# A change to a kernel

A Trainium2 kernel in raw Bass. Each change is traced through the code before it is run; then its result is given, and at the end why.

## The inputs

From the reference program:

~~~python
kernel_name = 'mk_cond_resid_d2_seqx_r4_aac9f7'
~~~

The reference program's inputs, by name, type and shape:

~~~text
x: float32 [8, 512, 256]
cond_256: float32 [8, 64]
L0_cond_Wqkv: float32 [768, 256]
L0_cond_bqkv: float32 [768]
L0_cond_Wout: float32 [256, 256]
L0_cond_bout: float32 [256]
L0_cond_Wc1: float32 [256, 320]
L0_cond_bc1: float32 [256]
L0_cond_Wc2: float32 [16, 256]
L0_cond_bc2: float32 [16]
L0_cond_We1: float32 [256, 64]
L0_cond_be1: float32 [256]
L0_cond_We2: float32 [256, 256]
L0_cond_be2: float32 [256]
L0_cond_ln_g: float32 [256]
L0_cond_ln_b: float32 [256]
L1_cond_rms_w: float32 [256]
L1_cond_wg_W: float32 [256, 8]
L1_cond_wg_b: float32 [8]
L1_cond_gg_W: float32 [64, 8]
L1_cond_gg_b: float32 [8]
L1_cond_W1: float32 [8, 256, 512]
L1_cond_b1: float32 [8, 512]
L1_cond_W2: float32 [8, 512, 512]
L1_cond_b2: float32 [8, 512]
L1_cond_W3: float32 [8, 512, 256]
L1_cond_b3: float32 [8, 256]
~~~

## The kernel

This version passes the check below. Parts that the changes do not touch are left out, as marked.

~~~python
from contextlib import ExitStack
import numpy as np
import concourse.bass as bass
from concourse import mybir
P = 128
B, S, E = 8, 512, 256
H, HD = 16, 16
CD = 64
NX, M = 8, 512
T = B * S
ET = E // P
TT = S // P
# ... lines 13 to 19 stand in the diff
RING = 3
TS = 256
TILES_MAX = 2 * T // TS + NX
# ... lines 23 to 28 stand in the diff
ACT = mybir.ActivationFunctionType
# ... lines 30 to 36 stand in the diff
    "ln_g": [B, E], "ln_b": [B, E], "pe": [P, ET, S], "ident": [P, P],
    "rms_w": [P, ET], "wg": [P, ET, NX], "gate_b": [P, 2, NX], "gg": [CD, NX],
# ... lines 39 to 64 stand in the diff
        expert = sb("expert", [P, TILES_MAX + 2], I32)
        route(nc, banks, dram, w, x1, gbias, wgr, split, top, slots, expert, xs)
        experts(nc, banks, w, split, expert, xs, ys)
        combine(nc, x1, top, slots, ys, out)
def setup(nc, dram, banks, w, x1, fa, cbias, gbias, wgr):
    with ExitStack() as own:
        def sb(name, shape, dt=F32):
            return own.enter_context(nc.sbuf_tensor(name, shape, dt))
        loaded = own.enter_context(nc.semaphore("loaded"))
        x_loaded = own.enter_context(nc.semaphore("x_loaded"))
# ... lines 75 to 80 stand in the diff
        sq = sb("sq", [B, E])
        fpT = sb("fpT", [P, ET, B])
# ... lines 83 to 86 left out
        def _(sp):
            sp.dma_start(x1[:, :, :], dram["x"]).then_inc(x_loaded, 16)
            for n, t in w.items():
                sp.dma_start(t[tuple(slice(None) for _ in t.shape)], dram[n]).then_inc(loaded, 16)
        @block.gpsimd
        def _(pool):
            pool.wait_ge(loaded, 16 * len(w))
            pool.wait_ge(x_loaded, 16)
# ... lines 95 to 97 left out
        def _(pe):
            pe.wait_ge(loaded, 16 * len(w))
            for m in range(ET):
                nc.tensor.matmul(banks[0][:, m * B:(m + 1) * B], w["we1"][:, m * P:(m + 1) * P], w["cT"][:, :],
                                 start=(m == 0), stop=True, skip_group_check=True)
                nc.tensor.matmul(banks[2][:, m * B:(m + 1) * B], w["wc1c"][:, m * P:(m + 1) * P], w["cT"][:, :],
                                 start=(m == 0), stop=True, skip_group_check=True).then_inc(pe_done, 1)
            pe.wait_ge(dve_done, 1)
            for b in range(B):
                last = nc.tensor.matmul(banks[3][:, b * NX:(b + 1) * NX], crep[:, b, :], w["gg"][:, :],
                                        start=(b == 0), stop=True, skip_group_check=True)
# ... lines 109 to 111 left out
                last = nc.tensor.matmul(banks[4][0:B, 0:E], e1[:, k, :], w["we2"][:, k, :], start=(k == 0), stop=(k == ET - 1))
# ... lines 113 to 115 left out
                last = nc.tensor.transpose(banks[5][:, k * B:(k + 1) * B], fp[:, k * P:(k + 1) * P], w["ident"][0:B, 0:B])
# ... lines 117 to 123 left out
                last = nc.tensor.transpose(banks[7][:, t * B:(t + 1) * B], lg[:, t * P:(t + 1) * P], w["ident"][0:B, 0:B])
            last.then_inc(pe_done, 1)
        @block.scalar
        def _(act):
            act.wait_ge(loaded, 16 * len(w))
            act.wait_ge(pe_done, 2)
            for m in range(ET):
                nc.scalar.activation(e1[:, m, :], banks[0][:, m * B:(m + 1) * B], ACT.Relu,
                                     bias=w["be1"][:, m:m + 1]).then_inc(act_done, 1)
            for m in range(ET):
                nc.scalar.activation(cbias[:, m, :], banks[2][:, m * B:(m + 1) * B], ACT.Identity,
                                     bias=w["bc1"][:, m:m + 1])
# ... lines 136 to 141 left out
        def _(dve):
# ... lines 143 to 148 left out
            chain(nc.vector.tensor_copy(crep[:, :, :], w["cT"][:, :, None].to_broadcast([CD, B, P])))
            for k in range(ET):
                last = nc.vector.tensor_scalar(wgr[:, k, :], w["wg"][:, k, :], w["rms_w"][:, k:k + 1], None, ALU.mult)
# ... lines 152 to 156 left out
            chain(nc.vector.tensor_tensor(gb, gb, w["gate_b"][:, 1:2, :].to_broadcast([P, B, NX]), ALU.add))
            dve.wait_ge(pe_done, 4)
            chain(nc.vector.tensor_tensor(fp[:, :], banks[4][0:B, 0:E], w["be2"][:, :], ALU.add))
# ... lines 160 to 171 left out
            chain(nc.vector.scalar_tensor_tensor(fp[:, :], fp[:, :], st[:, 4:5], w["ln_g"][:, :],
                                                 ALU.mult, ALU.mult))
            chain(nc.vector.tensor_tensor(fp[:, :], fp[:, :], w["ln_b"][:, :], ALU.add))
# ... lines 175 to 179 left out
            chain(nc.vector.reciprocal(st[:, 7:8], st[:, 6:7]))
            chain(nc.vector.tensor_scalar(lg[:, :], lg[:, :], st[:, 7:8], COUPLING, ALU.mult, ALU.mult))
# ... lines 182 to 213 stand in the diff
def misc_base(kind, b):
    return len(FIRST) if kind == "first" else len(FIRST) + len(kept("first")) + (b - 1) * len(ORDER)
def misc_use(kind, b, task):
    return misc_base(kind, b) + kept(kind).index(task)
TAIL_BASE = misc_base("last", B - 1) + len(kept("last"))
def lead_block(kind, b, g, jt):
    at = g * TT + jt + LEAD
    if at < SLOTS:
        return b, at
    return None if kind == "last" else (b + 1, at - SLOTS)
def after(engine, semaphore, count):
# ... lines 225 to 246 stand in the diff
        z = sb("z", [P, TT, H])
        ez = sb("ez", [P, TT, H])
        coh = sb("coh", [P, TT, H])
        div = sb("div", [P, TT, G])
        rdiv = sb("rdiv", [P, TT, G])
        att = sb("att", [P, TT, E])
        attT = sb("attT", [P, ET, S])
# ... lines 254 to 294 stand in the diff
                if n >= RING:
# ... lines 296 to 316 stand in the diff
                    pe.wait_ge(out_copied, b * NG + g)
                for h in range(G):
# ... lines 319 to 338 stand in the diff
                    for t in range(TT):
                        for e in range(ET):
# ... lines 341 to 343 left out
                elif what == "vs":
                    for t in range(TT):
# ... lines 346 to 363 stand in the diff
                            r = slice((2 * i + t) * P, (2 * i + t + 1) * P)
                            last = nc.tensor.matmul(misc[:, t * E:(t + 1) * E], attT[:, e, r], w["wo"][:, e, :],
# ... lines 366 to 435 stand in the diff
                            act.wait_ge(b_ready, b * TILES + n + 1)
# ... lines 437 to 444 stand in the diff
            def reduce_block(b, at):
                g, it = at // TT, at % TT
# ... lines 447 to 468 stand in the diff
                    dve.wait_ge(link, n + 1)
                    nc.vector.tensor_scalar(z[:, :, :], z[:, :, :], -88.0, None, ALU.max).then_inc(z_ready, 1)
                    nc.vector.tensor_copy(facur[:, :], fa[:, :, bass.ds(b, 1)].rearrange("p t b -> p (t b)"))\
                        .then_inc(misc_read, 1)
                    return n + 1
                elif what == "vs":
                    nc.vector.tensor_copy(vsum[:, :], misc[:, 0:E]).then_inc(misc_read, 1)
                elif what == "at":
                    nc.vector.tensor_copy(attT[:, i, :], misc[:, :]).then_inc(misc_read, 1)
                elif what == "op":
                    rows = x1[:, bass.ds((b - 1) * TT + 2 * i, 2), :].rearrange("p t e -> p (t e)")
                    nc.vector.tensor_tensor(rows, misc[:, :], rows, ALU.add).then_inc(misc_read, 1)
                elif what == "ot":
# ... lines 482 to 488 stand in the diff
                    dve.wait_ge(link, n + 2)
                    dst = att[:, :, i * G * HD:(i + 1) * G * HD].rearrange("p t (h d) -> p t h d", h=G)
                    scaled = nc.vector.tensor_tensor(dst, o[:, :, :, 0:HD],
                                                     rdiv[:, :, :, None].to_broadcast([P, TT, G, HD]), ALU.mult)
                    if i < NG - 1:
                        scaled.then_inc(misc_read, 1)
# ... lines 495 to 497 left out
                    for t in range(TT):
                        last = nc.vector.scalar_tensor_tensor(att[:, t, :], vsum[:, :], facur[:, t:t + 1],
                                                              att[:, t, :], ALU.mult, ALU.add)
# ... lines 501 to 521 stand in the diff
                        if (g, jt) == (1, 0):
                            dve.wait_ge(ez_ready, b + 1)
                            nc.vector.tensor_scalar(coh[:, :, :], ez[:, :, :], 1e-8 / KEEP, (1.0 + 1e-8) / KEEP,
                                                    ALU.mult, ALU.add).then_inc(link, 1)
# ... lines 526 to 532 stand in the diff
            batches(dve, body)
            copy_out(B * NG - 1)
# ... lines 535 to 537 left out
def route(nc, banks, dram, w, x1, gbias, wgr, split, top, slots, expert, xs):
# ... lines 539 to 543 left out
    with ExitStack() as own:
        def sb(name, shape, dt=F32):
# ... lines 546 to 551 stand in the diff
        ssq = sb("ssq", [P, NT])
        root = sb("root", [P, NT])
# ... lines 554 to 558 left out
        both = sb("both", [P, NT, NX])
# ... lines 560 to 566 left out
        raw_in = [sem(f"raw_in{i}") for i in range(2)]
        hi_done, lo_done = sem("hi_done"), sem("lo_done")
        turned, copied, gated = sem("turned"), sem("copied"), sem("gated")
        squares = sem("squares")
        act_done, pe_done, link = sem("route_act"), sem("route_pe"), sem("route_link")
        ones_set, sorted_, placed, scattered = sem("ones_set"), sem("sorted"), sem("placed"), sem("scattered")
        logits, below, sums = banks[2], banks[3], banks[4]
        block = own.enter_context(nc.Block())
        def column(t, at):
# ... lines 576 to 581 stand in the diff
                sp.dma_start(raw[:, n % 2, :], column(dram[name], at)).then_inc(raw_in[n % 2], 16)
        @block.tensor
        def _(pe):
# ... lines 585 to 590 left out
            for t in range(NT):
                if t >= 2:
                    pe.wait_ge(copied, t - 1)
                for e in range(ET):
                    last = nc.tensor.transpose(banks[t % 2][:, e * P:(e + 1) * P], x1[:, t, e * P:(e + 1) * P],
                                               w["ident"][:, :])
                last.then_inc(turned, 1)
# ... lines 598 to 603 stand in the diff
            nc.tensor.matmul(below[:, 0:NT * NX], w["tri"][:, :], marks, start=True, stop=True)
            nc.tensor.matmul(sums[:, 0:NT * NX], ones[:, :], marks, start=True, stop=True).then_inc(pe_done, 1)
        @block.scalar
        def _(act):
            def square(t):
                after(act, squares, t)
                nc.scalar.activation(junk[:, :], x1[:, bass.ds(t, 1), :].rearrange("p a f -> p (a f)"),
                                     ACT.Square, accum_out=ssq[:, bass.ds(t, 1)]).then_inc(squares, 1)
# ... lines 612 to 618 left out
            for n, (name, at) in enumerate(chunks):
                act.wait_ge(raw_in[n % 2], 16 * (n // 2 + 1))
                nc.scalar.activation(column(split[name][0], at), raw[:, n % 2, :], ACT.Copy, scale=WSCALE).then_inc(hi_done, 1)
        @block.vector
        def _(dve):
# ... lines 624 to 633 left out
            for t in range(NT):
                dve.wait_ge(turned, t + 1)
                if t >= 2:
                    dve.wait_ge(gated, t - 1)
                V.tensor_copy(x1T[:, t % 2, :, :].rearrange("p e n -> p (e n)"), banks[t % 2][:, 0:E]).then_inc(copied, 1)
# ... lines 639 to 652 left out
            chain(V.tensor_tensor(g2[:, :, :], gate[:, :, :], over_experts(tmp), ALU.subtract))
            dve.wait_ge(act_done, 2)
# ... lines 655 to 660 stand in the diff
                chain(V.tensor_tensor(key[:, :, :], src[:, :, :], over_experts(top[:, i, :]), ALU.is_lt))
                chain(V.scalar_tensor_tensor(key[:, :, :], key[:, :, :], float(NX), each_expert(w["count"]),
                                             ALU.mult, ALU.add))
                chain(V.tensor_reduce(tmp[:, :], key[:, :, :], X, ALU.min))
                chain(V.tensor_tensor(hot[i][:, :, :], each_expert(w["count"]), over_experts(tmp), ALU.is_equal))
                if i == 0:
                    chain(V.scalar_tensor_tensor(g2[:, :, :], hot[0][:, :, :], -2.0, gate[:, :, :], ALU.mult, ALU.add))
                    src = g2
            V.tensor_tensor(both[:, :, :], hot[0][:, :, :], hot[1][:, :, :], ALU.add).then_inc(sorted_, 1)
# ... lines 670 to 672 left out
            cur, step = 0, 1
            while step < NT:
# ... lines 675 to 677 left out
                cur, step = 1 - cur, 2 * step
# ... lines 679 to 690 left out
            chain(V.tensor_scalar(expert[:, :], w["count"][:, :], float(NX - 1), None, ALU.min))
# ... lines 692 to 708 left out
        def _(pool):
# ... lines 710 to 716 left out
def experts(nc, banks, w, split, expert, xs, ys):
    MT = M // P
    SUB = TS // P
    with ExitStack() as own:
        def sb(name, shape, dt=F32):
            return own.enter_context(nc.sbuf_tensor(name, shape, dt))
        def sem(name):
            return own.enter_context(nc.semaphore(name))
# ... lines 725 to 730 left out
        x_in, turned, x_hi, x_lo = sem("xt_in"), sem("xt_turned"), sem("x_hi"), sem("x_lo")
# ... lines 732 to 738 left out
        bias = [w["b1"], w["b2"]]
# ... lines 740 to 751 left out
            def body(i):
                sp.wait_ge(turned, i + 2)
                load(i + 2)
                sp.wait_ge(y_done, i + 1)
                sp.dma_start(ys[bass.ds(i * TS, TS), :].rearrange("(s p) e -> p s e", p=P), y[:, :, :]).then_inc(y_out, 16)
# ... lines 757 to 760 left out
            def turn(i):
                pe.wait_ge(x_in, (i + 1) * 16)
                after(pe, x_lo, i)
                for e in range(ET):
                    for s in range(SUB):
                        last = nc.tensor.transpose(t_bank[:, (e * SUB + s) * P:(e * SUB + s + 1) * P],
                                                   x[:, s, e * P:(e + 1) * P], w["ident"][:, :])
                last.then_inc(turned, 1)
# ... lines 769 to 805 left out
            def body(i):
                e = expert_of(i)
                e_next = expert_of(i + 1)
                hidden(1, i, e)
                hidden(0, i + 1, e_next)
                turn(i + 2)
                final(i, e)
# ... lines 813 to 830 left out
            def body(i):
                take_hidden(1, i)
                take_hidden(0, i + 1)
                take_turned(i + 2)
            turns(act, body)
        @block.vector
        def _(dve):
# ... lines 838 to 847 left out
            def take_final(i):
# ... lines 849 to 851 left out
                for s in range(SUB):
                    last = nc.vector.scalar_tensor_tensor(y[:, s, :], y_bank[:, s * E:(s + 1) * E], 1.0 / WSCALE,
# ... lines 854 to 859 left out
            def body(i):
                take_hidden(1, i)
                take_hidden(0, i + 1)
                take_turned(i + 2)
                take_final(i)
            turns(dve, body)
        @block.gpsimd
        def _(pool):
# ... lines 868 to 873 left out
            def body(i):
                take_hidden(1, i)
                take_hidden(0, i + 1)
            turns(pool, body)
def combine(nc, x1, top, slots, ys, out):
    NT, RINGS = T // P, 4
    with ExitStack() as own:
        def sem(name):
            return own.enter_context(nc.semaphore(name))
# ... lines 883 to 888 left out
        def _(pool):
# ... lines 890 to 897 left out
        def _(dve):
            for t in range(NT):
# ... lines 900 to 903 left out
                nc.vector.scalar_tensor_tensor(x1[:, t, :], g[:, 1, t % RINGS, :], top[:, 1, t:t + 1],
                                               part[:, t % RINGS, :], ALU.mult, ALU.add).then_inc(added, 1)
        @block.sync
        def _(sp):
            for c in range(NT // TT):
                sp.wait_ge(added, (c + 1) * TT)
                sp.dma_start(out[:, c * TT:(c + 1) * TT, :], x1[:, c * TT:(c + 1) * TT, :]).then_inc(stored, 16)
            sp.wait_ge(stored, 16 * (NT // TT))
def kernel(**inputs):
# ... lines 913 to 916 left out
    dram = {}
    for n, shape in INPUTS.items():
        assert list(arrays[n].shape) == shape, n
        dram[n] = nc.dram_tensor("in_" + n, shape, F32, kind="ExternalInput").ap()
# ... lines 921 to 924 left out
def layout(i):
    def cols(a):
        return np.asarray(a).reshape(-1, P).T
    def rows(a):
        a = np.asarray(a)
# ... lines 930 to 951 stand in the diff
        "wc2": rows(np.asarray(i["L0_cond_Wc2"]).T), "bc2": rep(i["L0_cond_bc2"]),
# ... lines 953 to 970 left out
~~~

## The check

Each version is built for the chip and then run in the instruction-level simulator with its race detector on. The run must end, and the outputs must be finite and agree with the reference within bounds. A version can fail by a data race, a semaphore race, a deadlock, NaN or inf, wrong values, a read of memory that it has not written, or a refusal by the build. The simulator fills memory that was never written with NaN and refuses most reads of bytes that still belong to an earlier tile.

## Change 1, to the kernel above

~~~diff
--- before.py
+++ after.py
@@ -13,7 +13,11 @@
 G = 4
 NG = H // G
 HW = 32
-SHIFT = HD
+SUM = HD
+Q_PARTS = (0, 1, 2, 0, 1, 0)
+K_PARTS = (0, 0, 0, 1, 1, 2)
+STACK = HD * len(Q_PARTS)
+SHIFTS = 2
 COUPLING = 0.3 * 0.7
 KEEP = 1.0 - COUPLING
 SCALE = 1.0 / float(HD) ** 0.5
@@ -23,6 +27,7 @@
 WSCALE = 16.0
 F32 = mybir.dt.float32
 F16 = mybir.dt.float16
+BF16 = mybir.dt.bfloat16
 I32 = mybir.dt.int32
 F32R = mybir.dt.float32r
 ALU = mybir.AluOpType
@@ -30,7 +35,7 @@
 X = mybir.AxisListType.X
 INPUTS = {
     "xT": [P, ET, T], "x": [P, T // P, E],
-    "wq": [P, ET, NG * P], "wk": [P, ET, NG * P], "bq": [P, NG], "bk": [P, NG],
+    "wq": [P, ET, E], "wk": [P, ET, E], "bq": [P, ET], "bk": [P, ET],
     "wv": [P, ET, E], "bv": [P, E], "wo": [P, ET, E], "bo": [P, E],
     "wc1x": [P, ET, E], "wc1c": [CD, E], "bc1": [P, ET], "wc2": [P, ET, H], "bc2": [P, H],
     "cT": [CD, B], "we1": [CD, E], "be1": [P, ET], "we2": [P, ET, E], "be2": [B, E],
@@ -39,26 +44,30 @@
     "w1": [P, NX, ET, M], "b1": [P, NX, M // P], "w2": [P, NX, M // P, M], "b2": [P, NX, M // P],
     "w3": [P, NX, M // P, E], "b3": [P, NX, E], "tri": [P, P], "count": [P, TILES_MAX + 2],
 }
-KEPT_ON_CHIP = ("rms_w", "gate_b", "b1", "b2", "b3", "ident", "tri", "count")
+FOR_SETUP = ("wc1c", "bc1", "cT", "we1", "be1", "we2", "be2", "ln_g", "ln_b", "pe", "rms_w", "wg", "gate_b", "gg")
+FOR_ATTENTION = ("wq", "wk", "bq", "bk", "wv", "bv", "wo", "bo", "wc1x", "wc2", "bc2")
+FOR_EXPERTS = ("b1", "b2", "b3", "tri", "count")
 def program(nc, dram, out, dbg=None):
     with ExitStack() as ctx:
         def sb(name, shape, dt=F32):
             return ctx.enter_context(nc.sbuf_tensor(name, shape, dt))
         banks = [ctx.enter_context(nc.psum_tensor(f"bank{i}", [P, 512], F32)) for i in range(8)]
-        w = {n: sb("w_" + n, INPUTS[n]) for n in KEPT_ON_CHIP}
+        w = {"ident": sb("w_ident", [P, P])}
         x1 = sb("x1", [P, T // P, E])
         gbias = sb("gbias", [P, B, NX])
         wgr = sb("wgr", [P, ET, NX])
         xs = nc.dram_tensor("xs", [(TILES_MAX + 2) * TS, E], F32).ap()
+        parts_dram = nc.dram_tensor("parts_dram", [3, 2 * E, S], BF16).ap()
         ys = nc.dram_tensor("ys", [TILES_MAX * TS, E], F32).ap()
         with ExitStack() as own:
-            for n, shape in INPUTS.items():
-                if n not in KEPT_ON_CHIP + ("xT", "x", "w1", "w2", "w3"):
-                    w[n] = own.enter_context(nc.sbuf_tensor("w_" + n, shape, F32))
+            for n in FOR_ATTENTION:
+                w[n] = own.enter_context(nc.sbuf_tensor("w_" + n, INPUTS[n], F32))
             fa = own.enter_context(nc.sbuf_tensor("fa", [P, TT, B], F32))
             cbias = own.enter_context(nc.sbuf_tensor("cbias", [P, ET, B], F32))
             setup(nc, dram, banks, w, x1, fa, cbias, gbias, wgr)
-            attention(nc, banks, dram, w, x1, fa, cbias, xs)
+            attention(nc, banks, dram, w, x1, fa, cbias, xs, parts_dram)
+        for n in FOR_EXPERTS:
+            w[n] = sb("w_" + n, INPUTS[n])
         split = {n: (sb(n + "_hi", INPUTS[n], F16), sb(n + "_lo", INPUTS[n], F16)) for n in ("w1", "w2", "w3")}
         top = sb("top", [P, 2, T // P])
         slots = sb("slots", [P, 2, T // P], I32)
@@ -75,6 +84,7 @@
         pe_done = own.enter_context(nc.semaphore("setup_pe"))
         dve_done = own.enter_context(nc.semaphore("setup_dve"))
         act_done = own.enter_context(nc.semaphore("setup_act"))
+        w = dict(w, **{n: sb("w_" + n, INPUTS[n]) for n in FOR_SETUP})
         crep = sb("crep", [CD, B, P])
         e1 = sb("e1", [P, ET, B])
         fp = sb("fp", [B, E])
@@ -182,32 +192,32 @@
             dve.wait_ge(pe_done, 7)
             chain(nc.vector.tensor_copy(fa[:, :, :], banks[7][:, 0:TT * B].rearrange("p (t b) -> p t b", t=TT)))
 PLAN = {
-    (0, 0): [("q", 3), ("k", 3)],
-    (0, 1): [("v", 3), ("c1", 0)],
-    (0, 2): [("ot", 3), ("c1", 1)],
-    (0, 3): [("mt", 1), ("coh", 0)],
+    (0, 0): [("pj", 0), ("pj", 1)],
+    (0, 1): [("mt", 1), ("v", 3)],
+    (0, 2): [("ot", 3), ("pj", 2)],
+    (0, 3): [("coh", 0), ("pj", 3)],
     (1, 0): [("at", 0), ("vs", 0)],
-    (1, 1): [("q", 0), ("k", 0)],
-    (1, 2): [("ot", 0), ("v", 0)],
-    (1, 3): [("mt", 2), ("at", 1)],
-    (2, 0): [("q", 1), ("k", 1)],
-    (2, 1): [("v", 1), ("op", 0)],
+    (1, 1): [("mt", 2), ("v", 0)],
+    (1, 2): [("ot", 0), ("c1", 0)],
+    (1, 3): [("at", 1), ("c1", 1)],
+    (2, 0): [("op", 0)],
+    (2, 1): [("mt", 3), ("v", 1)],
     (2, 2): [("ot", 1), ("op", 1)],
-    (2, 3): [("mt", 3)],
-    (3, 0): [("q", 2), ("k", 2)],
-    (3, 1): [("v", 2)],
+    (2, 3): [],
+    (3, 0): [],
+    (3, 1): [("mt", 0), ("v", 2)],
     (3, 2): [("ot", 2)],
-    (3, 3): [("mt", 0)],
+    (3, 3): [],
 }
 LAST_WORK = [("ot", 3), ("at", 0), ("at", 1), ("op", 0), ("op", 1)]
-NEXT_WORK = [(c, g) for g in range(NG - 1) for c in "qkv"] + [("mt", 0)]
+NEXT_WORK = [("pj", i) for i in range(4)] + [("c1", 0), ("c1", 1)] + [("v", g) for g in range(NG - 1)] + [("mt", 0)]
 FIRST, TAIL = NEXT_WORK, LAST_WORK
-ON_ACT = ("q", "k", "c1")
 ORDER = [task for step in range(NG) for slot in range(TT) for task in PLAN[step, slot]]
-LEAD = 6
+LEAD = 2 * TT
 TILES = NG * TT * G
 SLOTS = NG * TT
 LINKS = 2 * NG + 3
+READS = 16 * 2 * len(Q_PARTS)
 def kept(kind):
     left_out = {"first": LAST_WORK, "mid": [], "last": NEXT_WORK}[kind]
     return [task for task in ORDER if task not in left_out]
@@ -225,22 +235,27 @@
     if not (isinstance(count, int) and count == 0):
         engine.wait_ge(semaphore, count)
 def batches(engine, body):
-    body("first", 0)
-    with engine.Fori(1, B - 1) as b:
-        body("mid", b)
-    body("last", B - 1)
-def attention(nc, banks, dram, w, x1, fa, cbias, xs):
+    body("first", 0, 0)
+    with engine.Fori(0, (B - 2) // 2) as pair:
+        body("mid", 2 * pair + 1, 1)
+        body("mid", 2 * pair + 2, 0)
+    body("last", B - 1, 1)
+def attention(nc, banks, dram, w, x1, fa, cbias, xs, parts_dram):
     with ExitStack() as own:
         def sb(name, shape, dt=F32):
             return own.enter_context(nc.sbuf_tensor(name, shape, dt))
         def sem(name):
             return own.enter_context(nc.semaphore(name))
-        xT = sb("xT", [P, ET, S])
-        q = sb("q", [P, NG, S])
-        qs = sb("qs", [P, 2, S])
-        k = sb("k", [P, NG, S])
+        xT = sb("xT", [P, 2, ET, S])
+        parts = sb("parts", [P, 3, 2 * ET, S], BF16)
+        rest = sb("rest", [P, 2 * ET, S])
+        q = sb("q", [P, 2, H, S], BF16)
+        k = sb("k", [P, 2, H, S], BF16)
         v = sb("v", [P, TT, NG, G, HW])
-        mx = sb("mx", [P, 2, TT, G, HW])
+        mx = sb("mx", [P, 2, TT, G])
+        mxp = sb("mxp", [P, 2, TT, SHIFTS, G], BF16)
+        shift = sb("shift", [SHIFTS * G, 2, S], BF16)
+        ident = sb("ident16", [P, P], BF16)
         pr = sb("pr", [P, TT, G, S])
         oT = sb("oT", [P, S])
         hT = sb("hT", [P, ET, S])
@@ -254,41 +269,100 @@
         vsum = sb("vsum", [P, E])
         facur = sb("facur", [P, TT])
         ones = sb("ones", [P, P])
-        zeros = sb("zeros", [P, 4 * E])
+        zeros = sb("zeros", [P, 2 * E])
         cleared = sem("cleared")
         xs_cleared = sem("xs_cleared")
-        x_in = sem("x_in")
+        x_in = [sem("x_in0"), sem("x_in1")]
+        first_part = sem("first_part")
+        second_part, parts_done = sem("second_part"), sem("parts_done")
+        parts_out = sem("parts_out")
+        stack_in = sem("stack_in")
         a_ready, a_read = sem("a_ready"), sem("a_read")
         b_ready, b_read = sem("b_ready"), sem("b_read")
+        max_first, mx_split = sem("max_first"), sem("mx_split")
+        shift_in = sem("shift_in")
         slots_free = sem("slots_free")
         out_copied = sem("out_copied")
         misc_ready, misc_read = sem("misc_ready"), sem("misc_read")
         z_ready, ez_ready = sem("z_ready"), sem("ez_ready")
         link = sem("link")
         a_bank, b_bank, pv_bank, misc = banks[0:RING], banks[RING:2 * RING], banks[6], banks[7]
+        turned_shift = misc[0:SHIFTS * G, 0:S // 2].bitcast(BF16)
         block = own.enter_context(nc.Block())
         @block.sync
         def _(sp):
-            sp.dma_start(xT[:, :, :], dram["xT"][:, :, 0:S]).then_inc(x_in, 16)
-            def load_next(kind, b):
-                sp.wait_ge(misc_ready, misc_use(kind, b, ("c1", 1)) + 1)
-                sp.dma_start(xT[:, :, :], dram["xT"][:, :, bass.ds((b + 1) * S, S)]).then_inc(x_in, 16)
-            sp.wait_ge(cleared, 5)
-            for t in range((TILES_MAX + 2) * TS // (4 * P)):
-                sp.dma_start(xs[t * 4 * P:(t + 1) * 4 * P, :].rearrange("(p r) e -> p (r e)", r=4),
+            def load_x(b, par):
+                sp.dma_start(xT[:, par, :, :], dram["xT"][:, :, bass.ds(b * S, S)]).then_inc(x_in[par], 16)
+            def make_stacks(b, par):
+                sp.wait_ge(parts_done, 4 * b + 4)
+                for c in range(3):
+                    sp.dma_start(parts_dram[c].rearrange("(i p) n -> p i n", p=P), parts[:, c, :, :]).then_inc(parts_out, 16)
+                sp.wait_ge(parts_out, 48 * b + 48)
+                for j in range(len(Q_PARTS)):
+                    rows = slice(j * HD, (j + 1) * HD)
+                    for stack, c, first in ((q, Q_PARTS[j], 0), (k, K_PARTS[j], E)):
+                        sp.dma_start(stack[rows, par, :, :], parts_dram[c][first:first + E, :]
+                                     .rearrange("(h d) n -> d h n", d=HD)).then_inc(stack_in, 16)
+            load_x(0, 0)
+            load_x(1, 1)
+            make_stacks(0, 0)
+            sp.wait_ge(cleared, 6)
+            rows = 2 * P
+            for t in range((TILES_MAX + 2) * TS // rows):
+                sp.dma_start(xs[t * rows:(t + 1) * rows, :].rearrange("(p r) e -> p (r e)", r=2),
                              zeros[:, :]).then_inc(xs_cleared, 16)
-            load_next("first", 0)
-            with sp.Fori(1, B - 1) as b:
-                load_next("mid", b)
-            sp.wait_ge(xs_cleared, 16 * ((TILES_MAX + 2) * TS // (4 * P)))
+            def body(kind, b, par):
+                if kind == "last":
+                    return
+                if not (isinstance(b, int) and b == 0):
+                    sp.wait_ge(stack_in, READS * (b + 1))
+                make_stacks(b + 1, 1 - par)
+                sp.wait_ge(stack_in, READS * (b + 2))
+            def load_after(kind, b, par):
+                first = (b + 2) * S if isinstance(b, int) else sp.snap((b + 2) * S)
+                sp.wait_ge(misc_ready, misc_use(kind, b, ("v", 3)) + 1)
+                sp.dma_start(xT[:, par, :, :], dram["xT"][:, :, bass.ds(first, S)]).then_inc(x_in[par], 16)
+            def turn(kind, b, par, more=True):
+                if more:
+                    load_after(kind, b, par)
+                body(kind, b, par)
+            turn("first", 0, 0)
+            with sp.Fori(0, (B - 4) // 2) as pair:
+                turn("mid", 2 * pair + 1, 1)
+                turn("mid", 2 * pair + 2, 0)
+            turn("mid", B - 3, 1)
+            turn("mid", B - 2, 0, more=False)
+            sp.wait_ge(xs_cleared, 16 * ((TILES_MAX + 2) * TS // rows))
         @block.gpsimd
         def _(pool):
+            nc.gpsimd.memset(zeros[:, :], 0.0).then_inc(cleared, 1)
             nc.gpsimd.memset(ones[:, :], 1.0).then_inc(cleared, 1)
-            nc.gpsimd.memset(mx[:, :, :, :, :], 0.0).then_inc(cleared, 1)
-            nc.gpsimd.memset(v[:, :, :, :, SHIFT + 1:HW], 0.0).then_inc(cleared, 1)
-            nc.gpsimd.memset(v[:, :, :, :, SHIFT:SHIFT + 1], 1.0).then_inc(cleared, 1)
+            nc.gpsimd.memset(v[:, :, :, :, SUM + 1:HW], 0.0).then_inc(cleared, 1)
+            nc.gpsimd.memset(v[:, :, :, :, SUM:SUM + 1], 1.0).then_inc(cleared, 1)
+            nc.gpsimd.tensor_copy(ident[:, :], w["ident"][:, :]).then_inc(cleared, 1)
             nc.gpsimd.memset(z[:, :, :], 0.0).then_inc(slots_free, TT)
-            nc.gpsimd.memset(zeros[:, :], 0.0).then_inc(cleared, 1)
+            def split(b):
+                for i in range(4):
+                    pool.wait_ge(misc_read, misc_of_pj(b, i) + 1)
+                    pool.wait_ge(cleared, 5)
+                    nc.gpsimd.tensor_copy(parts[:, 1, i, :], rest[:, i, :]).then_inc(second_part, 1)
+                    pool.wait_ge(second_part, 4 * b + i + 1)
+                    nc.gpsimd.tensor_tensor(parts[:, 2, i, :], rest[:, i, :], parts[:, 1, i, :],
+                                            ALU.subtract).then_inc(parts_done, 1)
+            def misc_of_pj(b, i):
+                if isinstance(b, int) and b == 0:
+                    return FIRST.index(("pj", i))
+                if isinstance(b, int) and b == 1:
+                    return misc_use("first", 0, ("pj", i))
+                return misc_use("mid", b - 1, ("pj", i))
+            split(0)
+            pool.wait_ge(parts_done, 4)
+            nc.gpsimd.memset(k[STACK:STACK + SHIFTS, :, :, :], 1.0).then_inc(cleared, 1)
+            pool.wait_ge(cleared, 6)
+            def body(kind, b, par):
+                if kind != "last":
+                    split(b + 1)
+            batches(pool, body)
         @block.tensor
         def _(pe):
             def bank_free(read, b, n):
@@ -296,21 +370,22 @@
                     pe.wait_ge(read, b * TILES + n - RING + 1)
                 elif not (isinstance(b, int) and b == 0):
                     pe.wait_ge(read, b * TILES)
-            def a_block(b, at):
+            def a_block(b, at, par):
                 g, it = at // TT, at % TT
+                if at == 0:
+                    pe.wait_ge(stack_in, READS * (b + 1))
                 for h in range(G):
                     n = at * G + h
                     bank_free(a_read, b, n)
-                    r = slice(HW * h, HW * h + HW)
-                    nc.tensor.matmul(a_bank[n % RING][:, :], q[r, g, it * P:(it + 1) * P], k[r, g, :],
-                                     start=True, stop=True, tile_position=(HW * h, 0)).then_inc(a_ready, 1)
-            def b_block(b, g, jt):
+                    nc.tensor.matmul(a_bank[n % RING][:, :], q[0:STACK, par, g * G + h, it * P:(it + 1) * P],
+                                     k[0:STACK, par, g * G + h, :], start=True, stop=True).then_inc(a_ready, 1)
+            def b_block(b, g, jt, par):
                 for h in range(G):
                     n = (g * TT + jt) * G + h
                     bank_free(b_read, b, n)
-                    r = slice(HW * h, HW * h + HW)
-                    nc.tensor.matmul(b_bank[n % RING][:, :], k[r, g, jt * P:(jt + 1) * P], qs[r, g % 2, :],
-                                     start=True, stop=True, tile_position=(HW * h, 0)).then_inc(b_ready, 1)
+                    r = slice(0, STACK + SHIFTS)
+                    nc.tensor.matmul(b_bank[n % RING][:, :], k[r, par, g * G + h, jt * P:(jt + 1) * P],
+                                     q[r, par, g * G + h, :], start=True, stop=True).then_inc(b_ready, 1)
             def pv(b, g, jt):
                 pe.wait_ge(b_read, b * TILES + (g * TT + jt + 1) * G)
                 if jt == 0 and not (isinstance(b, int) and b == 0 and g == 0):
@@ -319,20 +394,24 @@
                     last = nc.tensor.matmul(pv_bank[HW * h:HW * h + HW, :], v[:, jt, g, h, :], pr[:, jt, h, :],
                                             start=(jt == 0), stop=(jt == TT - 1), tile_position=(0, HW * h))
                 last.then_inc(slots_free, 1)
-            def product(task, no):
+            def turned(src):
+                for t in range(TT):
+                    last = nc.tensor.transpose(misc[:, t * P:(t + 1) * P], src(t), w["ident"][:, :])
+                return last
+            def product(task, no, par):
                 what, i = task
-                if not (isinstance(no, int) and no == 0):
-                    pe.wait_ge(misc_read, no)
-                if what in ("q", "k", "c1"):
-                    wt = w[{"q": "wq", "k": "wk", "c1": "wc1x"}[what]]
+                after(pe, misc_read, no)
+                if what in ("pj", "c1"):
+                    wt = w["wc1x"] if what == "c1" else w["wq"] if i < ET else w["wk"]
+                    f = i % ET
                     for e in range(ET):
-                        last = nc.tensor.matmul(misc[:, :], wt[:, e, i * P:(i + 1) * P], xT[:, e, :],
+                        last = nc.tensor.matmul(misc[:, :], wt[:, e, f * P:(f + 1) * P], xT[:, par, e, :],
                                                 start=(e == 0), stop=(e == ET - 1))
                 elif what == "v":
                     n = G * HD
                     for t in range(TT):
                         for e in range(ET):
-                            last = nc.tensor.matmul(misc[:, t * n:(t + 1) * n], xT[:, e, t * P:(t + 1) * P],
+                            last = nc.tensor.matmul(misc[:, t * n:(t + 1) * n], xT[:, par, e, t * P:(t + 1) * P],
                                                     w["wv"][:, e, i * n:(i + 1) * n], start=(t == 0 and e == 0),
                                                     stop=(e == ET - 1), skip_group_check=True)
                 elif what == "coh":
@@ -346,18 +425,13 @@
                         last = nc.tensor.matmul(misc[:, 0:E].rearrange("p (g h d) -> p g h d", g=NG, h=G), ones[:, :],
                                                 v[:, t, :, :, 0:HD], start=(t == 0), stop=(t == TT - 1))
                 elif what == "ot":
-                    for t in range(TT):
-                        last = nc.tensor.transpose(misc[:, t * P:(t + 1) * P], oT[:, t * P:(t + 1) * P],
-                                                   w["ident"][:, :])
+                    last = turned(lambda t: oT[:, t * P:(t + 1) * P])
                 elif what == "mt":
                     for t in range(TT):
-                        last = nc.tensor.transpose(misc[:, t * P:(t + 1) * P],
-                                                   mx[:, i % 2, t, :, :].rearrange("p h r -> p (h r)"),
-                                                   w["ident"][:, :])
+                        last = nc.tensor.transpose(turned_shift[:, t * P:(t + 1) * P],
+                                                   mxp[:, i % 2, t, :, :].rearrange("p c h -> p (c h)"), ident[:, :])
                 elif what == "at":
-                    for t in range(TT):
-                        last = nc.tensor.transpose(misc[:, t * P:(t + 1) * P], att[:, t, i * P:(i + 1) * P],
-                                                   w["ident"][:, :])
+                    last = turned(lambda t: att[:, t, i * P:(i + 1) * P])
                 elif what == "op":
                     for t in range(2):
                         for e in range(ET):
@@ -366,70 +440,84 @@
                                                     start=(t == 0 and e == 0), stop=(e == ET - 1),
                                                     skip_group_check=True)
                 last.then_inc(misc_ready, 1)
-            def inputs_ready(task, b):
+            def inputs_ready(task, b, par):
                 what, i = task
-                if task == ("q", 0):
-                    pe.wait_ge(x_in, 16 * (b + 2))
                 if what == "mt":
-                    step = i * TT * G if i > 0 else TILES
-                    pe.wait_ge(a_read, b * TILES + step + TT * G)
+                    pe.wait_ge(mx_split, b * NG + (i if i > 0 else NG) + 1)
                 if what == "ot":
                     pe.wait_ge(out_copied, b * NG + (i + 1 if i < NG - 1 else 0))
-            pe.wait_ge(cleared, 4)
-            pe.wait_ge(x_in, 16)
+            pe.wait_ge(cleared, 5)
+            pe.wait_ge(x_in[0], 16)
             for no, task in enumerate(FIRST):
                 if task == ("mt", 0):
-                    pe.wait_ge(misc_read, no)
                     for at in range(TT):
-                        a_block(0, at)
-                    pe.wait_ge(a_read, TT * G)
-                product(task, no)
+                        a_block(0, at, 0)
+                    pe.wait_ge(mx_split, 1)
+                product(task, no, 0)
             for at in range(TT, LEAD):
-                a_block(0, at)
-            def body(kind, b):
+                a_block(0, at, 0)
+            def body(kind, b, par):
                 for g in range(NG):
                     for jt in range(TT):
                         if jt == 0:
-                            pe.wait_ge(misc_read, misc_use(kind, b, ("mt", g)) + 1 if g else misc_base(kind, b))
-                        b_block(b, g, jt)
+                            pe.wait_ge(shift_in, 32 * (b * NG + g + 1))
+                        if kind == "first" and g == 0 and jt == 0:
+                            pe.wait_ge(cleared, 6)
+                        b_block(b, g, jt, par)
                         lead = lead_block(kind, b, g, jt)
                         if lead is not None:
-                            a_block(*lead)
+                            a_block(*lead, par if g * TT + jt + LEAD < SLOTS else 1 - par)
                         tasks = [t if t in kept(kind) else None for t in PLAN[g, jt]] + [None] * 2
                         for i, task in enumerate(tasks[:2]):
                             if task is not None:
-                                inputs_ready(task, b)
-                                product(task, misc_use(kind, b, task))
+                                if task == ("pj", 0):
+                                    x_loaded(kind, b, par)
+                                else:
+                                    inputs_ready(task, b, par)
+                                product(task, misc_use(kind, b, task), 1 - par if task in NEXT_WORK else par)
                             if i == 0 and (g, jt) == (0, 0):
                                 if kind != "first":
                                     pv(b - 1, NG - 1, TT - 1)
                             elif i == 0:
                                 pv(b, g if jt else g - 1, (jt - 1) % TT)
+            def x_loaded(kind, b, par):
+                pe.wait_ge(x_in[1 - par], (b + 1 + 2 - (1 - par)) * 8)
             batches(pe, body)
             pv(B - 1, NG - 1, TT - 1)
             for n, task in enumerate(TAIL):
-                inputs_ready(task, B)
-                product(task, TAIL_BASE + n)
+                inputs_ready(task, B, 0)
+                product(task, TAIL_BASE + n, 0)
         @block.scalar
         def _(act):
-            def read_misc(task, no, b):
-                what, i = task
+            def hidden_layer(i, no, b):
                 act.wait_ge(misc_ready, no + 1)
-                if what == "c1":
-                    nc.scalar.activation(hT[:, i, :], misc[:, :], ACT.Tanh,
-                                         bias=cbias[:, i, bass.ds(b, 1)]).then_inc(misc_read, 1)
-                else:
-                    nc.scalar.activation((q if what == "q" else k)[:, i, :], misc[:, :], ACT.Identity,
-                                         bias=w["b" + what][:, i:i + 1]).then_inc(misc_read, 1)
+                nc.scalar.activation(hT[:, i, :], misc[:, :], ACT.Tanh,
+                                     bias=cbias[:, i, bass.ds(b, 1)]).then_inc(misc_read, 1)
+            def take_first(i, no, b):
+                act.wait_ge(misc_ready, no + 1)
+                after(act, parts_out, 48 * b)
+                nc.scalar.activation(parts[:, 0, i, :], misc[:, :], ACT.Identity,
+                                     bias=w["bq" if i < ET else "bk"][:, i % ET:i % ET + 1]).then_inc(first_part, 1)
+            def store_shift(no, g, par):
+                act.wait_ge(misc_read, no + 1)
+                for c in range(SHIFTS):
+                    act.dma_start(q[STACK + c:STACK + c + 1, par, g * G:(g + 1) * G, :],
+                                  shift[c * G:(c + 1) * G, g % 2, :]).then_inc(shift_in, 16)
             for no, task in enumerate(FIRST):
-                if task[0] in ON_ACT:
-                    read_misc(task, no, 0)
-            def body(kind, b):
+                if task[0] == "pj":
+                    take_first(task[1], no, 0)
+                if task[0] == "c1":
+                    hidden_layer(task[1], no, 0)
+            store_shift(FIRST.index(("mt", 0)), 0, 0)
+            def body(kind, b, par):
                 for g in range(NG):
                     for jt in range(TT):
                         if (g, jt) == (1, 0):
                             act.wait_ge(z_ready, b + 1)
                             nc.scalar.activation(ez[:, :, :], z[:, :, :], ACT.Exp, scale=-1.0).then_inc(ez_ready, 1)
+                        if jt == 2 and not (kind == "last" and g == NG - 1):
+                            store_shift(misc_use(kind, b, ("mt", (g + 1) % NG)), (g + 1) % NG,
+                                        par if g < NG - 1 else 1 - par)
                         act.wait_ge(slots_free, b * SLOTS + g * TT + jt + 1)
                         for h in range(G):
                             n = (g * TT + jt) * G + h
@@ -437,8 +525,10 @@
                             nc.scalar.activation(pr[:, jt, h, :], b_bank[n % RING][:, :], ACT.Exp,
                                                  scale=SCALE).then_inc(b_read, 1)
                         for task in PLAN[g, jt]:
-                            if task in kept(kind) and task[0] in ON_ACT:
-                                read_misc(task, misc_use(kind, b, task), b)
+                            if task in kept(kind) and task[0] == "pj":
+                                take_first(task[1], misc_use(kind, b, task), b + 1)
+                            if task in kept(kind) and task[0] == "c1":
+                                hidden_layer(task[1], misc_use(kind, b, task), b + 1)
             batches(act, body)
         @block.vector
         def _(dve):
@@ -447,22 +537,36 @@
                 for h in range(G):
                     n = at * G + h
                     dve.wait_ge(a_ready, b * TILES + n + 1)
-                    nc.vector.tensor_reduce(mx[:, g % 2, it, h, SHIFT:SHIFT + 1], a_bank[n % RING][:, :], X,
+                    nc.vector.tensor_reduce(mx[:, g % 2, it, h:h + 1], a_bank[n % RING][:, :], X,
                                             ALU.max).then_inc(a_read, 1)
+            def split_maxima(step, g):
+                dve.wait_ge(a_read, (step + 1) * TT * G)
+                m = mx[:, g % 2, :, :]
+                nc.vector.tensor_scalar(mxp[:, g % 2, :, 0, :], m, -1.0, None, ALU.mult).then_inc(max_first, 1)
+                dve.wait_ge(max_first, step + 1)
+                nc.vector.scalar_tensor_tensor(mxp[:, g % 2, :, 1, :], m, -1.0, mxp[:, g % 2, :, 0, :],
+                                               ALU.mult, ALU.subtract).then_inc(mx_split, 1)
             def copy_out(step):
                 dve.wait_ge(slots_free, (step + 2) * TT)
                 nc.vector.tensor_copy(oT[:, :], pv_bank[:, :]).then_inc(out_copied, 1)
             def read_misc(task, no, b, n):
                 what, i = task
                 dve.wait_ge(misc_ready, no + 1)
-                if what == "v":
+                if what == "pj":
+                    dve.wait_ge(first_part, 4 * (b + 1) + i + 1)
+                    after(dve, parts_done, 4 * (b + 1))
+                    nc.vector.scalar_tensor_tensor(rest[:, i, :], misc[:, :],
+                                                   w["bq" if i < ET else "bk"][:, i % ET:i % ET + 1],
+                                                   parts[:, 0, i, :], ALU.add, ALU.subtract).then_inc(misc_read, 1)
+                elif what == "v":
                     nc.vector.tensor_tensor(
                         v[:, :, i, :, 0:HD], misc[:, 0:TT * G * HD].rearrange("p (t h d) -> p t h d", t=TT, h=G),
                         w["bv"][:, i * G * HD:(i + 1) * G * HD].rearrange("p (h d) -> p h d", h=G)[:, None, :, :]
                         .to_broadcast([P, TT, G, HD]), ALU.add).then_inc(misc_read, 1)
                 elif what == "mt":
-                    nc.vector.tensor_tensor(qs[:, i % 2, :], q[:, i, :], misc[:, :],
-                                            ALU.subtract).then_inc(misc_read, 1)
+                    if not (isinstance(b, int) and b * NG + (i or NG) < 2):
+                        dve.wait_ge(shift_in, 32 * (b * NG + (i or NG) - 1))
+                    nc.vector.tensor_copy(shift[:, i % 2, :], turned_shift).then_inc(misc_read, 1)
                 elif what == "coh":
                     nc.vector.tensor_tensor(z[:, :, :], misc[:, 0:TT * H].rearrange("p (t h) -> p t h", t=TT),
                                             w["bc2"][:, None, :].to_broadcast([P, TT, H]), ALU.add).then_inc(link, 1)
@@ -482,7 +586,7 @@
                     dve.wait_ge(misc_read, no)
                     dve.wait_ge(link, n)
                     o = misc[:, :].rearrange("p (t h r) -> p t h r", t=TT, h=G)
-                    nc.vector.tensor_tensor(div[:, :, :], o[:, :, :, SHIFT], coh[:, :, i * G:(i + 1) * G],
+                    nc.vector.tensor_tensor(div[:, :, :], o[:, :, :, SUM], coh[:, :, i * G:(i + 1) * G],
                                             ALU.mult).then_inc(link, 1)
                     dve.wait_ge(link, n + 1)
                     nc.vector.reciprocal(rdiv[:, :, :], div[:, :, :]).then_inc(link, 1)
@@ -501,21 +605,24 @@
                     last.then_inc(misc_read, 1)
                     return n + 3
                 return n
-            dve.wait_ge(cleared, 4)
+            dve.wait_ge(cleared, 5)
             for no, task in enumerate(FIRST):
                 if task == ("mt", 0):
                     for at in range(TT):
                         reduce_block(0, at)
-                if task[0] not in ON_ACT:
-                    read_misc(task, no, 0, 0)
+                    split_maxima(0, 0)
+                if task[0] != "c1":
+                    read_misc(task, no, -1, 0)
             for at in range(TT, LEAD):
                 reduce_block(0, at)
             def links_before(kind, b):
                 return 0 if kind == "first" else LINKS - 3 + (b - 1) * LINKS
-            def body(kind, b):
+            def body(kind, b, par):
                 n = links_before(kind, b)
                 for g in range(NG):
                     for jt in range(TT):
+                        if jt == 0 and not (kind == "last" and g == NG - 1):
+                            split_maxima(b * NG + g + 1, (g + 1) % NG)
                         lead = lead_block(kind, b, g, jt)
                         if lead is not None:
                             reduce_block(*lead)
@@ -526,7 +633,7 @@
                             n = n + 1
                         tasks = [t if t in kept(kind) else None for t in PLAN[g, jt]] + [None] * 2
                         for i, task in enumerate(tasks[:2]):
-                            if task is not None and task[0] not in ON_ACT:
+                            if task is not None and task[0] != "c1":
                                 n = read_misc(task, misc_use(kind, b, task), b, n)
                             if i == 0 and jt == 0 and not (kind == "first" and g == 0):
                                 copy_out(b * NG + g - 1)
@@ -546,6 +653,7 @@
             return own.enter_context(nc.sbuf_tensor(name, shape, dt))
         def sem(name):
             return own.enter_context(nc.semaphore(name))
+        loaded = sem("inputs_in")
         raw = sb("raw", [P, 2, CHUNK])
         x1T = sb("x1T", [P, 2, ET, P])
         junk = sb("junk", [P, E])
@@ -576,6 +684,8 @@
             return t[:, :, :, :].rearrange("p e k n -> p (e k n)")[:, at:at + CHUNK]
         @block.sync
         def _(sp):
+            for name in FOR_EXPERTS:
+                sp.dma_start(w[name][tuple(slice(None) for _ in INPUTS[name])], dram[name]).then_inc(loaded, 16)
             for n, (name, at) in enumerate(chunks):
                 if n >= 2:
                     sp.wait_ge(lo_done, n - 1)
@@ -598,6 +708,7 @@
                 if t >= 1:
                     gates(t - 1)
             gates(NT - 1)
+            pe.wait_ge(loaded, 16 * len(FOR_EXPERTS))
             pe.wait_ge(ones_set, 1)
             pe.wait_ge(sorted_, 1)
             marks = both[:, :, :].rearrange("p t e -> p (t e)")
@@ -655,6 +766,7 @@
             chain(V.reduce_sum(tmp[:, :], gate[:, :, :], axis=X))
             chain(V.reciprocal(root[:, :], tmp[:, :]))
             chain(V.tensor_tensor(gate[:, :, :], gate[:, :, :], over_experts(root), ALU.mult))
+            dve.wait_ge(loaded, 16 * len(FOR_EXPERTS))
             src = gate
             for i in range(2):
                 chain(V.tensor_reduce(top[:, i, :], src[:, :, :], X, ALU.max))
@@ -930,22 +1042,14 @@
         return a.reshape(-1, P, a.shape[-1]).transpose(1, 0, 2)
     def rep(a, n=P):
         return np.broadcast_to(np.asarray(a), (n, np.asarray(a).shape[-1]))
-    def strips(a):
-        a = np.asarray(a)
-        wide = np.zeros((a.shape[0], H, HW), a.dtype)
-        wide[:, :, 0:HD] = a.reshape(a.shape[0], H, HD)
-        return wide.reshape(a.shape[0], H * HW)
     x = np.asarray(i["x"]).reshape(T, E)
     wqkv, bqkv = np.asarray(i["L0_cond_Wqkv"]), np.asarray(i["L0_cond_bqkv"])
     wc1 = np.asarray(i["L0_cond_Wc1"])
-    bk = strips(bqkv[None, E:2 * E]).reshape(H, HW).copy()
-    bk[:, SHIFT] = 1.0
     rate = np.float32(10000.0) ** np.repeat(np.arange(0, E, 2, dtype=np.float32) / np.float32(E), 2)
     pe = np.sin(np.arange(S, dtype=np.float32)[:, None] / rate[None, :]).astype(np.float32)
     return {
         "xT": rows(x.T), "x": x.reshape(T // P, P, E).transpose(1, 0, 2),
-        "wq": rows(strips(wqkv[0:E].T)), "wk": rows(strips(wqkv[E:2 * E].T)),
-        "bq": cols(strips(bqkv[None, 0:E]).reshape(-1)), "bk": cols(bk.reshape(-1)),
+        "wq": rows(wqkv[0:E].T), "wk": rows(wqkv[E:2 * E].T), "bq": cols(bqkv[0:E]), "bk": cols(bqkv[E:2 * E]),
         "wv": rows(wqkv[2 * E:].T), "bv": rep(bqkv[2 * E:]),
         "wo": rows(np.asarray(i["L0_cond_Wout"]).T), "bo": rep(i["L0_cond_bout"]),
         "wc1x": rows(wc1[:, 0:E].T), "wc1c": wc1[:, E:].T, "bc1": cols(i["L0_cond_bc1"]),
~~~

### Trace

1. Hunks, in order.
- Constants: `SUM`, `Q_PARTS`, `K_PARTS`, `STACK` = 96, `SHIFTS` = 2, `BF16`; `wq`, `wk`, `bq`, `bk` lose their strips.
- `KEPT_ON_CHIP` becomes `FOR_SETUP`, `FOR_ATTENTION`, `FOR_EXPERTS`; `parts_dram` is new.
- `setup` allocates its own inputs.
- `PLAN`, `NEXT_WORK`, `LEAD` = 8 and `READS` = 192 change.
- `batches` runs two batches per trip, with `par`.
- `attention` gets `parts`, `rest`, bf16 `q`/`k`, `mxp`, `shift`, `ident16` and new semaphores; the SP and Pool streams are rewritten.
- PE, ACT and DVE streams follow: `pj` tasks, stacked matmuls, bf16 `mt`, `store_shift`, `split_maxima`.
- `route` loads `FOR_EXPERTS` under `loaded`; `layout` drops `strips`.

2. Space in attention, bytes per partition. Outer: ident 512, `x1` 32768, `gbias` 256, `wgr` 64, attention weights 12496, `fa` 128, `cbias` 64: 46288. Inner: `xT` 8192, `parts` 12288, `rest` 8192, `q` and `k` 65536, `v` 8192, `mx`, `mxp`, `shift`, ident16 2560, `pr` 32768, `oT` 2048, `hT` 4096, small tensors 896, `att` and `attT` 8192, the rest 3600: 156560. The total is 202848. The Trainium skill gives about 208 KiB usable, 212992. It fits with nearly 10 KiB left.

3. Weights by name. Setup reads `we1`, `wc1c`, `gg`, `we2`, `be2` and `ln_g`, all in `FOR_SETUP`; its `w` is rebuilt before `loaded` is counted with `len(w)`. Route reads `count` only after `dve.wait_ge(loaded, 16 * len(FOR_EXPERTS))` in the printed lines, and `tri` after PE's equal wait. Some route lines are left out; nothing printed reads these earlier.

4. Projection chain, batch 0. PE writes `misc` for pj0. ACT waits `misc_ready` 1, writes `parts[:, 0, 0, :]`, raises `first_part` to 1. DVE waits `first_part` 4*(−1+1)+0+1 = 1, then reads `misc` and writes `rest`, raising `misc_read`. So ACT and DVE never touch the bank together, and PE's next product waits on `misc_read`. Pool waits `misc_read` 1, writes part 1, waits `second_part` 1 before reading it, writes part 2 and raises `parts_done`. The Pool read-after-write has its wait.

5. Reuse at batch 1. ACT calls `take_first(..., b + 1)` and waits `parts_out` 48, so the stores from `parts` have landed. DVE waits `parts_done` 4 before overwriting `rest`. Pool's `misc_of_pj(1, i)` is `misc_use("first", 0, ...)`; in the loop `split(b + 1)` uses `misc_use("mid", b, ...)`. Those are the indices PE uses.

6. Does `make_stacks(1, 1)` overwrite `parts_dram` while batch 0's reads are in flight? SP skips the `stack_in` wait for b = 0. It does wait `parts_done` 8; that needs pj tasks of batch 1, issued by PE only after `pe.wait_ge(stack_in, READS * (b + 1))` = 192. All twelve loads have finished by then. For later b the explicit wait stands. DRAM write to read is ordered by `sp.wait_ge(parts_out, 48 * b + 48)`.

7. `xT` and parity. `x_loaded` gives, for b = 0: x_in[1] ≥ 16; b = 1: x_in[0] ≥ 32; b = 2: x_in[1] ≥ 32; b = 3: x_in[0] ≥ 48. Loads are 0, 1, then b + 2 for b = 0..5, ending at batch 7. `load_after` waits for ("v", 3), the last reader of that half: pj, c1 and v0 to v2 of that batch have lower task numbers. SP's loop covers b = 1..4, then 5, then 6 without a load. This agrees.

8. Writing q/k half 1−par while batch b−1's matmuls still read it? The stacks for b+1 follow pj tasks placed after b_block(b,0,0), and the skill says matmuls complete in program order. That orders the writes.

9. Row maxima. With `LEAD` 8, DVE at body (g,0) has reduced groups through g+1; `split_maxima(b*NG+g+1)` waits `a_read` (step+1)*16, which is then reachable. At g = 3 the target is group 0 of the next batch, reduced at (2,0..3). At (g,0) the lead block writes `mx[g % 2]`, last read by the split at (g−1,0); its a_block follows PE's `shift_in` wait, which rests on that split through mt. `mxp` halves return two steps later, after DVE has seen the earlier mt's `misc_ready`.

10. Shift transfer. The mt product writes bf16 transposes into `misc[0:8, 0:256]` viewed as bf16: input, identity and output are all bf16, runs are 128 long and begin on 256 bytes, so the paired-word rule is met. DVE reads PSUM at bf16, legal for reads. mt of step s waits `mx_split` s+1. ACT's `store_shift` waits `misc_read` no+1, then sends two DMAs of 16.

11. Can `shift_in` be met by mixed increments? b_block for step s waits 32*(s+1). The mt for s+1 comes after that wait on PE, so at most one pair is in flight. DVE's wait 32*(s−1) frees the half used two steps before. For s = 0 and 1 it is skipped: both halves are fresh.

12. Store shapes: destination `q[96+c:97+c, par, 4 heads, :]` is [1, 4, 512], source `shift[c*4:(c+1)*4, g % 2, :]` is [4, 512]. The element order is equal and dim 0 of each is the partition. Whether the builder wants equal rank the Trainium skill does not say; this stays a small doubt.

13. Contraction rows: b_block uses 98 rows. q rows 0..95 come from the stacks, awaited by a_block at at = 0; rows 96, 97 from `shift_in`; k rows 96, 97 from the memset, awaited by `cleared` 6 in the first body. The memset starts at partition 96. The six part products h·h, m·h, l·h, h·m, m·m, h·l keep nearly fp32 accuracy; the rounding of the shift cancels against the `SUM` column.

14. Deadlock at startup: PE runs pj, c1, v, then a_block waits 192 from SP, which needs `parts_done` 4 from Pool. Pool then sets `cleared` 6 for SP's `xs` fill. In the body, ACT waits for mt at jt 2 after finishing exps of jt 0 and 1, and PE's mt sits at jt 1 and needs no later exp. At (2,0) PE waits `stack_in` for b+1; pj3 sat at (0,3). No cycle appears.

15. Task order: v0 at (1,1) follows pv(b,0,3) at (1,0); v1, v2 likewise, and v3 at (0,1) follows pv(b−1,3,3) at (0,0). c1 for b+1 at (1,2) follows coh at (0,3), so `hT` is safe. ot3, coh, ot0 keep their order, so `LINKS` holds. at1 at (1,3) reads columns 128..255 while ot0 wrote 0..63. The `xs` fill runs 42 pieces of 256 rows, which covers 10752 rows.

16. Weighing: no fault was found. The riskiest access is the rewrite of `parts_dram` for batch 1 without its own SP wait, closed by `pe.wait_ge(stack_in, READS * (b + 1))` through `parts_done`. The remaining doubt is the build's view of the rank in `store_shift`. The forecast is a pass.

Verdict before the run: it passes the check (chance of passing: 80 in 100).

### Result

The version passed the check.

## Why change 1 passed

A near version failed with a data race:

~~~text
RaceCondition: Serialization hazard (Pool instruction with Q7 core 6 writing SBUF partitions 96-111 then Pool instruction with Q7 core 0 writing SBUF partitions 96-111): the earlier instruction is Pool instruction #20 and engine Pool is only synchronized with Pool instructions through #19 when the current instruction issues; two Q7 cores both reading, or both writing, the same 16 SBUF partitions at the same time can corrupt data and hang the Pool engine (seen on trn2 hardware). Make the Pool engine wait for the earlier instruction's completion before it issues the current one.
Earlier instruction:
[cut]
~~~

From that version to this one:

~~~diff
--- before.py
+++ after.py
@@ -320,6 +320,7 @@
                 sp.wait_ge(stack_in, READS * (b + 2))
             def load_after(kind, b, par):
+                first = (b + 2) * S if isinstance(b, int) else sp.snap((b + 2) * S)
                 sp.wait_ge(misc_ready, misc_use(kind, b, ("v", 3)) + 1)
-                load_x(b + 2, par)
+                sp.dma_start(xT[:, par, :, :], dram["xT"][:, :, bass.ds(first, S)]).then_inc(x_in[par], 16)
             def turn(kind, b, par, more=True):
                 if more:
@@ -344,4 +345,5 @@
                 for i in range(4):
                     pool.wait_ge(misc_read, misc_of_pj(b, i) + 1)
+                    pool.wait_ge(cleared, 5)
                     nc.gpsimd.tensor_copy(parts[:, 1, i, :], rest[:, i, :]).then_inc(second_part, 1)
                     pool.wait_ge(second_part, 4 * b + i + 1)
@@ -355,5 +357,7 @@
                 return misc_use("mid", b - 1, ("pj", i))
             split(0)
+            pool.wait_ge(parts_done, 4)
             nc.gpsimd.memset(k[STACK:STACK + SHIFTS, :, :, :], 1.0).then_inc(cleared, 1)
+            pool.wait_ge(cleared, 6)
             def body(kind, b, par):
                 if kind != "last":
~~~

The place most easily broken is Pool's `memset(k[STACK:STACK + SHIFTS, :, :, :], 1.0)`. By the settled rule, Q7 cores are counted from the operand's start partition. `STACK` is 96, so core 0 writes the two rows there, in the 96-111 group. The `split` instructions start at partition 0, so in them core 6 writes 96-111. The Trainium skill's GPSIMD page says Pool program order is no barrier between Q7 cores.

The near version went from `split(0)` straight to the memset. Its message names exactly this crossing: core 6 writing 96-111, then core 0 writing 96-111. The pair is likely the last `tensor_tensor` of `split(0)` and the memset, since the `second_part` waits cover the copies and nothing on Pool waited for `parts_done`. The bytes differ (`parts` against `k`), so the shared partitions decide, not an overlap of data.

Here `pool.wait_ge(parts_done, 4)` holds the memset until all four subtractions are complete, and `pool.wait_ge(cleared, 6)` holds the next `split` until the memset is complete. A version with only one of these was not run. The rule on two cores sharing 16 partitions comes from the message. The simulator's pass proves nothing about the chip.

The trace in hindsight. The forecast was right. The trace nevertheless missed the main risk: step 13 notes "The memset starts at partition 96" without asking which Q7 core serves it, and step 14 cites `cleared` 6 only for SP's fill and the startup order. Step 4 checks only the Pool read of part 1. Step 16 ranks the `parts_dram` rewrite as riskiest; its closing through `stack_in` 192 and `parts_done` 8 holds. Recounted: 202848 bytes, the `x_in` waits 16, 32, 32, 48, and 42 pieces making 10752 rows all stand. Step 12's doubt about rank is settled: the build accepted `store_shift`. Step 3 rested partly on left-out lines of `setup` and `route`.

To carry over. When a change adds a Pool instruction whose operand starts at another partition than its neighbours, count its Q7 cores from that start, and look for a completion wait both before and after it, even where the buffers differ.
